# A change to a kernel

A Trainium2 kernel in Tile for eight cores. Each change is traced through the code before it is run; then its result is given, and at the end why.

## The inputs

From the reference program:

~~~python
kernel_name = 'mk_rec_standalone_d1_rec_r8_a6d737'
~~~

The reference program's inputs, by name, type and shape, before any split over the cores:

~~~text
r_x: bfloat16 [1024, 50, 300]
r_label_embedding: bfloat16 [1024, 200, 300]
L0_rec_w1: bfloat16 [300, 8]
L0_rec_b1: bfloat16 [8]
L0_rec_w2: bfloat16 [8, 1]
L0_rec_w3: bfloat16 [300, 8]
L0_rec_b3: bfloat16 [8]
L0_rec_w4: bfloat16 [8, 1]
L0_rec_w5: bfloat16 [600, 300]
L0_rec_b5: bfloat16 [300]
L0_rec_w6: bfloat16 [300, 300]
L0_rec_b6: bfloat16 [300]
L0_rec_w7: bfloat16 [44850, 300]
L0_rec_b7: bfloat16 [300]
L0_rec_w8: bfloat16 [600, 300]
L0_rec_b8: bfloat16 [300]
L0_rec_v: bfloat16 [300, 4]
~~~

## The kernel

This version passes the check below.

~~~python
import numpy as np
import ml_dtypes
import concourse.bass as bass
from concourse import mybir
from concourse.masks import make_identity
dt = mybir.dt
BF = dt.bfloat16
F32 = dt.float32
OP = mybir.AluOpType
AF = mybir.ActivationFunctionType
AX = mybir.AxisListType
S8 = ("core_a", "core_b", "hbm")
GROUPS = [list(range(8))]
E = 300
T, R = 6, 8
PAD = -4294967295.0
NT, NA, NP = 9, 4, 12
PIECES = ((0, 4), (4, 7), (7, 8))
def input_shard_spec():
    return {"r_x": (S8, None, None), "r_label_embedding": (S8, None, None)}
def _tables():
    blocks = []
    for jb in range(38):
        lo, hi = 1 + R * jb, min(R * jb + R, 299)
        j0 = min(lo, 292)
        for ib in range(50):
            i0 = T * ib
            if i0 >= hi:
                continue
            blocks.append((i0, j0, lo, hi))
    assert len(blocks) <= 1024
    idx = np.zeros((8, 128, 2 + T), np.int32)
    msk = np.zeros((8, 128, T, R), np.float32)
    for n in range(1024):
        c, p = n % 8, n // 8
        i0, j0, lo, hi = blocks[n] if n < len(blocks) else (0, 1, 1, 0)
        idx[c, p, 0], idx[c, p, 1] = i0, j0
        for a in range(T):
            i = i0 + a
            idx[c, p, 2 + a] = i * (599 - i) // 2 + j0 - i - 1
            for t in range(R):
                j = j0 + t
                if lo <= j <= hi and i < j:
                    msk[c, p, a, t] = 1.0
    assert idx.min() >= 0 and idx[:, :, 2:].max() + R <= 44850
    return idx, msk
def kernel(tc, ins, outs):
    nc = tc.nc
    x, lab, w7 = ins["r_x"], ins["r_label_embedding"], ins["L0_rec_w7"]
    W = {k: ins["L0_rec_" + k] for k in ("w1", "b1", "w2", "w3", "b3", "w4", "w5", "b5", "w6", "b6", "b7", "w8", "b8", "v")}
    idx_np, msk_np = _tables()
    idx_d = nc.inline_tensor(idx_np, name="pair_idx")
    msk_d = nc.inline_tensor(msk_np, name="pair_msk")
    cst = np.zeros((128, 128 + 128), np.float32)
    for p in range(128):
        cst[p, (p % 16) * 8:(p % 16) * 8 + 8] = 1.0
        cst[p, 128 + (p % 8) * 16 + p // 8] = 1.0
    cst_d = nc.inline_tensor(cst.astype(ml_dtypes.bfloat16), name="sel_cst")
    bm_np = np.zeros((100, 2), np.float32)
    bm_np[:50, 0] = 1.0
    bm_np[50:, 1] = 1.0
    bm_d = nc.inline_tensor(bm_np, name="half_msk")
    hdr = [nc.dram_tensor(f"h_all{q}", [E, 256], BF) for q in range(4)]
    with (
        tc.sbuf_pool(name="const", bufs=1) as cp,
        tc.sbuf_pool(name="work", bufs=2) as wk,
        tc.psum_pool(name="ps", bufs=1) as pp,
    ):
        mine = [cp.tile([16, hi - lo, 200], BF, name=f"mine{lo}") for lo, hi in PIECES]
        every = [nc.dram_tensor(f"res_all{lo}", [8, hi - lo, 16, 200], BF) for lo, hi in PIECES]
        frs = [cp.tile([128, E], BF, name=f"fr{s}") for s in range(8)]
        with (
            tc.collective(
                replica_groups=GROUPS,
                shared_outs=[h[:, :] for h in hdr] + [f[:] for f in frs] + [e[:, :, :, :] for e in every],
                sems=12 + len(PIECES),
            ) as cc,
            tc.manual_schedule(),
        ):
            _body(tc, nc, cc, cp, wk, pp, x, lab, w7, W, idx_d, msk_d, cst_d, bm_d, hdr, mine, every, frs, outs)
def _body(tc, nc, cc, cp, wk, pp, x, lab, w7, W, idx_d, msk_d, cst_d, bm_d, hdr, mine, every, frs, outs):
    V, A, G, P, SP = nc.vector, nc.scalar, nc.gpsimd, nc.tensor, nc.sync
    big = lambda nm: wk.tile([128, 25, E], BF, name=nm, tag="big", bufs=4)
    def psum(shape, dtype, nm, tag="mm", bufs=3):
        return pp.tile(shape, dtype, name=nm, tag=tag, bufs=bufs)
    xq = []
    def load_x(q, parts):
        xt = big(f"xt{q}")[0:100, 0:16, :]
        for lo, hi in parts:
            SP.dma_start(out=xt[:, lo:hi, :], in_=x[32 * q + 2 * lo:32 * q + 2 * hi].rearrange("(g t) n e -> (t n) g e", t=2))
        xq.append(xt)
    load_x(0, ((0, 8), (8, 16)))
    pid = A.partition_id()
    it = cp.tile([128, 2 + T], dt.int32, name="it")
    A.dma_start(out=it[:], in_=idx_d[bass.ds(pid, 1), :, :].rearrange("a p n -> (a p) n"))
    w13 = cp.tile([100, 2, 3, 8], BF, name="w13")
    w24 = cp.tile([8, 2], BF, name="w24")
    b13 = cp.tile([8, 2], BF, name="b13")
    with nc.allow_non_contiguous_dma(reason="small weights"):
        for h, (a, b) in enumerate((("w1", "w2"), ("w3", "w4"))):
            A.dma_start(out=w13[:, h], in_=W[a][:, :].rearrange("(c p) t -> p c t", p=100))
            A.dma_start(out=w24[:, h:h + 1], in_=W[b][:, :])
            A.dma_start(out=b13[:, h:h + 1], in_=W["b1" if h == 0 else "b3"][:].rearrange("(t o) -> t o", o=1))
    load_x(1, ((0, 16),))
    w5 = cp.tile([100, 6, E], BF, name="w5")
    SP.dma_start(out=w5[:], in_=W["w5"][:, :].rearrange("(c p) e -> p c e", p=100))
    load_x(2, ((0, 16),))
    load_x(3, ((0, 16),))
    bm = cp.tile([100, 2], F32, name="bm")
    SP.dma_start(out=bm[:], in_=bm_d[:, :])
    br = cp.tile([9, 100], BF, name="br")
    for k, b in enumerate(("b5", "b6", "b7")):
        SP.dma_start(out=br[3 * k:3 * k + 3, :], in_=W[b][:].rearrange("(c e) -> c e", c=3))
    mk = cp.tile([128, T, R], F32, name="mk")
    pid2 = SP.partition_id()
    SP.dma_start(out=mk[:], in_=msk_d[bass.ds(pid2, 1), :, :, :].rearrange("a p n m -> (a p) n m"))
    cs = cp.tile([128, 256], BF, name="cs")
    SP.dma_start(out=cs[:], in_=cst_d[:, :])
    b8 = cp.tile([1, E], BF, name="b8")
    SP.dma_start(out=b8[:], in_=W["b8"][:].rearrange("(o e) -> o e", o=1))
    w6 = cp.tile([100, 3, E], BF, name="w6")
    SP.dma_start(out=w6[:], in_=W["w6"][:, :].rearrange("(c p) e -> p c e", p=100))
    w8 = cp.tile([100, 6, E], BF, name="w8")
    SP.dma_start(out=w8[:], in_=W["w8"][:, :].rearrange("(c p) e -> p c e", p=100))
    sel = cs[:, 0:128]
    gat = cs[:, 128:256].rearrange("p (g b) -> p g b", g=8)
    lts = []
    def load_label(s_):
        lt = big(f"lt{s_}")
        for lo, hi in ((0, 13), (13, 25)):
            SP.dma_start(out=lt[:, lo:hi, :], in_=lab[16 * s_:16 * (s_ + 1), :, :].rearrange("b (g k) u -> (b g) k u", g=8)[:, lo:hi, :])
        lts.append(lt)
    warm = cp.tile([128, 512], BF, name="warm")
    V.memset(warm[:], 0.0)
    ones = cp.tile([1, 128], BF, name="ones")
    V.memset(ones[:], 1.0)
    ident = cp.tile([128, 128], BF, name="ident")
    make_identity(nc, ident[:])
    idf = cp.tile([100, 100], F32, name="idf")
    make_identity(nc, idf[:])
    tl = cp.tile([1, 8], F32, name="tl")
    A.activation(tl[:], ones[0:1, 0:8], AF.Exp)
    pw_ = psum([128, 512], F32, "pwarm", "res", 1)
    for _ in range(9):
        P.matmul(pw_[:], lhsT=warm[:, 0:128], rhs=warm[:], start=True, stop=True)
    pbds = [cp.tile([100, 4, 144], BF, name=f"pbd{q}") for q in range(4)]
    for q in range(4):
        G.memset(pbds[q][:], 0.0)
    vi = cp.tile([128, T * 4], BF, name="vi")
    vj = cp.tile([128, R * 4], BF, name="vj")
    off = lambda k: bass.IndirectOffsetOnAxis(ap=it[:, k:k + 1], axis=0)
    G.indirect_dma_start(out=vi[:], out_offset=None, in_=W["v"][:, :], in_offset=off(0))
    G.indirect_dma_start(out=vj[:], out_offset=None, in_=W["v"][:, :], in_offset=off(1))
    wt = [cp.tile([128, R, E], BF, name=f"wt{a}") for a in range(T)]
    for a in range(T):
        G.indirect_dma_start(out=wt[a][:].rearrange("p r e -> p (r e)"), out_offset=None, in_=w7[:, :], in_offset=off(2 + a))
    gp = cp.tile([128, T, R, 4], F32, name="gp")
    vj4 = vj[:].rearrange("p (r c) -> p r c", c=4)
    for a in range(T):
        G.tensor_tensor(out=gp[:, a], in0=vj4, in1=vi[:, None, a * 4:(a + 1) * 4].to_broadcast([128, R, 4]), op=OP.mult)
    sela = cp.tile([128, 128, 8], BF, name="sela")
    G.tensor_copy(sela[:], ident[:, :, None].to_broadcast([128, 128, 8]))
    gg = cp.tile([128, T, R], F32, name="gg")
    def pair_g():
        V.tensor_reduce(out=gg[:], in_=gp[:], axis=AX.X, op=OP.add)
        V.tensor_tensor(out=gg[:], in0=gg[:], in1=mk[:], op=OP.mult)
    def scale(a, eng):
        for t in range(R):
            if (2 if t in (2, 6) else 1 if t == 4 else 0) != eng:
                continue
            o, sc = wt[a][:, t, :], gg[:, a, t:t + 1]
            if eng == 2:
                G.tensor_scalar(o, o, sc, None, op0=OP.mult)
            elif eng == 1:
                A.activation(o, o, AF.Copy, scale=sc)
            else:
                V.tensor_scalar(o, o, sc, None, op0=OP.mult)
    wab = cp.tile([100, 3, 2, 2], BF, name="wab")
    bz = cp.tile([32, 1], F32, name="bz")
    bT = cp.tile([100, 9], F32, name="bT")
    def score_weights():
        pm = psum([128, 512], F32, "pm")
        wT = cp.tile([8, 2, E], BF, name="wT")
        for h in range(2):
            pw = psum([8, 3, 100], BF, "pw", "acc", 2)
            for c in range(3):
                P.transpose(pw[:, c, :], w13[:, h, c, :], ident[0:100, 0:100])
            V.tensor_copy(wT[:, h, :].rearrange("t (c e) -> t c e", c=3), pw[:])
        b13x = cp.tile([8, 2, 2, 16], BF, name="b13x")
        V.memset(b13x[:], 0.0)
        for h in range(2):
            V.tensor_copy(b13x[:, h, h, :], b13[:, h:h + 1].to_broadcast([8, 16]))
        for h in range(2):
            for c in range(3):
                P.matmul(pm[0:100, h * 3 + c:h * 3 + c + 1], lhsT=wT[:, h, c * 100:(c + 1) * 100], rhs=w24[:, h:h + 1], start=True, stop=True)
        for h in range(2):
            P.matmul(pm[0:32, 8:9], lhsT=b13x[:, h].rearrange("t a b -> t (a b)"), rhs=w24[:, h:h + 1], start=(h == 0), stop=(h == 1))
        pmv = pm[0:100, 0:6].rearrange("p (h c) -> p c h", c=3)
        V.tensor_copy(wab[:, :, :, 0], pmv)
        V.tensor_tensor(out=wab[:, :, :, 1], in0=pmv, in1=wab[:, :, :, 0], op=OP.subtract)
        V.tensor_copy(bz[:], pm[0:32, 8:9])
    def bias_T():
        pbt = psum([100, 9], BF, "pbt")
        P.transpose(pbt[:], br[:], ident[0:9, 0:9])
        V.tensor_copy(bT[:], pbt[:])
    st = {}
    def tr(u):
        q, hf = u // 2, u % 2
        out = []
        for c in range(3):
            pt = psum([100, 8, 100], BF, "pt", "tp", 2)
            for g in range(8):
                P.transpose(pt[:, g, :], xq[q][:, 8 * hf + g, c * 100:(c + 1) * 100], ident[0:100, 0:100])
            xT = wk.tile([100, 8, 100], BF, name="xT", bufs=6)
            if c == 1:
                V.tensor_copy(xT[:], pt[:])
            else:
                A.copy(xT[:], pt[:])
            out.append(xT)
        st["xT", u] = out
    def score(u):
        q, hf = u // 2, u % 2
        if hf == 0:
            st["sc", q] = psum([100, 16, 2, 2], F32, "sc")
        sc = st["sc", q]
        for g in range(8):
            for c in range(3):
                P.matmul(sc[:, 8 * hf + g], lhsT=st["xT", u][c][:, g, :], rhs=wab[:, c].rearrange("p h l -> p (h l)"), start=(c == 0), stop=(c == 2))
    def mask_ops(q):
        xu = xq[q].bitcast(dt.uint16)
        m1 = wk.tile([100, 16, 150], dt.uint16, name="m1", tag="prod")
        for h in range(2):
            g = slice(8 * h, 8 * h + 8)
            V.tensor_tensor(out=m1[:, g], in0=xu[:, g, 0:150], in1=xu[:, g, 150:300], op=OP.bitwise_or)
            yield
        m2 = wk.tile([100, 16, 76], dt.uint16, name="m2", bufs=1)
        V.tensor_tensor(out=m2[:], in0=m1[:, :, 0:76], in1=m1[:, :, 74:150], op=OP.bitwise_or)
        yield
        m3 = wk.tile([100, 16, 38], dt.uint16, name="m3", bufs=1)
        V.tensor_tensor(out=m3[:], in0=m2[:, :, 0:38], in1=m2[:, :, 38:76], op=OP.bitwise_or)
        m4 = wk.tile([100, 16, 20], dt.uint16, name="m4", bufs=1)
        V.tensor_tensor(out=m4[:], in0=m3[:, :, 0:20], in1=m3[:, :, 18:38], op=OP.bitwise_or)
        yield
        V.tensor_scalar(m4[:], m4[:], 0x7FFF, None, op0=OP.bitwise_and)
        am = wk.tile([100, 16], F32, name="am", bufs=1)
        V.tensor_reduce(out=am[:], in_=m4[:], axis=AX.X, op=OP.max)
        zz = wk.tile([100, 2, 2, 16], F32, name="zz")
        st["zz", q] = zz
        live = wk.tile([100, 16], F32, name="live")
        V.tensor_scalar(live[:], am[:], 0.0, None, op0=OP.is_gt)
        V.tensor_scalar(zz[:, 1], live[:, None, :].to_broadcast([100, 2, 16]), -1.0, -PAD, op0=OP.add, op1=OP.mult)
        yield
    def step(gen, n=1):
        for _ in range(n):
            next(gen, None)
    def zsum(q):
        V.tensor_reduce(out=st["zz", q][:, 0].rearrange("p h g -> p g h"), in_=st["sc", q][:], axis=AX.X, op=OP.add)
    def z1(q):
        zz = st["zz", q]
        zt = psum([32, 2, 100], F32, "zt")
        for k in range(2):
            P.transpose(zt[:, k, :], zz[:, k].rearrange("p h g -> p (h g)"), idf[:])
        s = wk.tile([32, 100], F32, name="s")
        A.activation(s[:], zt[:, 0, :], AF.Exp, bias=bz[:])
        V.scalar_tensor_tensor(out=s[:], in0=zt[:, 1, :], scalar=0.0, in1=s[:], op0=OP.is_equal, op1=OP.mult)
        V.tensor_tensor(out=s[:], in0=s[:], in1=zt[:, 1, :], op=OP.add)
        nm = wk.tile([32, 2], F32, name="nm")
        V.tensor_reduce(out=nm[:], in_=s[:].rearrange("p (t n) -> p t n", t=2), axis=AX.X, op=OP.max, negate=True)
        pe = wk.tile([32, 2, 50], F32, name="pe")
        sm = wk.tile([32, 2], F32, name="sm")
        for t in range(2):
            A.activation(pe[:, t, :], s[:, t * 50:(t + 1) * 50], AF.Exp, bias=nm[:, t:t + 1], accum_out=sm[:, t:t + 1])
        st["pe", q] = pe, sm
    def z2(q):
        pe, sm = st["pe", q]
        rs = wk.tile([32, 2], F32, name="rs")
        V.reciprocal(rs[:], sm[:])
        pb = wk.tile([32, 2, 50], BF, name="pb")
        V.tensor_tensor(out=pb[:], in0=pe[:], in1=rs[:, :, None].to_broadcast([32, 2, 50]), op=OP.mult)
        ptr = psum([100, 2, 16], BF, "ptr")
        P.transpose(ptr[:].rearrange("p h g -> p (h g)"), pb[:].rearrange("p t n -> p (t n)"), ident[0:32, 0:32])
        pv = pbds[q][:].rearrange("p j (i x) -> p j i x", x=36)
        for t in range(2):
            V.tensor_scalar(pv[:, :, :, 2 * t:2 * t + 2], ptr[:].rearrange("p h (j i) -> p j i h", j=4), bm[:, t:t + 1], None, op0=OP.mult)
    def pool_q(q):
        pq = psum([128, E], F32, "pq", "acc", 2)
        for i in range(4):
            for j in range(4):
                P.matmul(pq[32 * j:32 * j + 32, :], lhsT=pbds[q][:, j, 32 * i:32 * i + 32], rhs=xq[q][:, 4 * j + i, :], start=(i == 0), stop=(i == 3), tile_position=(0, 32 * j), skip_group_check=True)
        qs = wk.tile([128, E], BF, name="qs")
        A.copy(qs[:], pq[:])
        st["qs", q] = qs
    def q_tr(q):
        qs = st["qs", q]
        pt = psum([100, 3, 128], BF, "qt")
        for c in range(3):
            P.transpose(pt[:, c, :], qs[:, c * 100:(c + 1) * 100], ident[:])
        qT = wk.tile([100, 2, 3, 32], BF, name="qT")
        pv = pt[:].rearrange("p c (j x) -> p c j x", x=32)[:, :, :, 0:16].rearrange("p c j (y h) -> p h c j y", h=2)
        V.tensor_copy(qT[:, 0].rearrange("p c (j y) -> p c j y", j=4), pv[:, 0])
        A.copy(qT[:, 1].rearrange("p c (j y) -> p c j y", j=4), pv[:, 1])
        st["qT", q] = qT
    hT = cp.tile([100, 3, 128], BF, name="hT")
    def dense_h(q):
        qT = st["qT", q]
        ph = psum([100, 3, 32], F32, "ph")
        for c in range(3):
            for k in range(6):
                P.matmul(ph[:, c, :], lhsT=w5[:, k, c * 100:(c + 1) * 100], rhs=qT[:, k // 3, k % 3, :], start=(k == 0), stop=(k == 5))
        hq = wk.tile([100, 3, 32], BF, name="hq", bufs=4)
        V.tensor_tensor(out=hq[:], in0=ph[:], in1=bT[:, 0:3, None].to_broadcast([100, 3, 32]), op=OP.add)
        inc = cc.remote_dma_broadcast_einops(hdr[q][:, :].rearrange("(c p) (r b) -> c p r b", c=3, r=8), hq[:], remote_sem=cc.sems[q], repeat="R p c b -> S c p R b")
        cc.wait_inc(cc.sems[q], inc, acquire=[hdr[q][:, :]])
        A.copy(hT[:, :, 32 * q:32 * (q + 1)], hq[:])
    hab = {}
    def expand(q):
        ha = wk.tile([128, T, 256], BF, name=f"ha{q}", tag="ha", bufs=2)
        hb = wk.tile([128, R, 256], BF, name=f"hb{q}", tag="hb", bufs=2)
        G.indirect_dma_start(out=ha[:].rearrange("p t b -> p (t b)"), out_offset=None, in_=hdr[q][:, :], in_offset=off(0))
        G.indirect_dma_start(out=hb[:].rearrange("p t b -> p (t b)"), out_offset=None, in_=hdr[q][:, :], in_offset=off(1))
        hab[q] = ha, hb
    tr(0)
    tr(1)
    score_weights()
    m = mask_ops(0)
    step(m, 5)
    score(0)
    tr(2)
    score(1)
    zsum(0)
    tr(3)
    z1(0)
    m = mask_ops(1)
    step(m, 2)
    score(2)
    tr(4)
    z2(0)
    step(m, 3)
    bias_T()
    score(3)
    zsum(1)
    pool_q(0)
    tr(5)
    z1(1)
    q_tr(0)
    m = mask_ops(2)
    step(m, 2)
    score(4)
    dense_h(0)
    tr(6)
    z2(1)
    step(m, 3)
    score(5)
    zsum(2)
    pool_q(1)
    tr(7)
    z1(2)
    q_tr(1)
    pair_g()
    for a in (0, 1):
        scale(a, 2)
    m = mask_ops(3)
    step(m, 2)
    score(6)
    dense_h(1)
    for a in (2, 3):
        scale(a, 2)
    step(m, 3)
    z2(2)
    score(7)
    zsum(3)
    pool_q(2)
    z1(3)
    q_tr(2)
    for a in (0, 1, 2):
        scale(a, 0)
        scale(a, 1)
    dense_h(2)
    expand(0)
    z2(3)
    pool_q(3)
    for a in (3, 4):
        scale(a, 0)
        scale(a, 1)
    q_tr(3)
    for a in (4, 5):
        scale(a, 2)
    dense_h(3)
    for a in (5,):
        scale(a, 0)
        scale(a, 1)
    expand(1)
    for s_ in range(4):
        load_label(s_)
    xas = {}
    def make_xa(s_, a):
        q, hf = s_ // 2, s_ % 2
        ha, hb = hab[q]
        xa = wk.tile([128, R, 128], BF, name="xa", bufs=12)
        bv = hb[:].rearrange("p t (r f b) -> p t r f b", r=8, f=2)[:, :, :, hf, :]
        av = ha[:].rearrange("p t (r f b) -> p t r f b", r=8, f=2)[:, :, :, hf, :]
        V.tensor_tensor(out=xa[:].rearrange("p t (r b) -> p t r b", r=8), in0=bv, in1=av[:, a:a + 1].to_broadcast([128, R, 8, 16]), op=OP.mult)
        xas[s_, a] = xa
    def cross_mm(s_, a):
        if a == 0:
            st["pf", s_] = psum([128, E], F32, "pf", "acc", 2)
        for t in range(R):
            P.matmul(st["pf", s_][:], lhsT=xas[s_, a][:, t, :], rhs=wt[a][:, t, :], start=(a == 0 and t == 0), stop=(a == T - 1 and t == R - 1))
    def send_f(s_):
        fs = wk.tile([128, E], BF, name="fs")
        A.copy(fs[:], st["pf", s_][:])
        sem = cc.sems[4 + s_]
        inc = cc.remote_dma_broadcast_einops(frs[s_][:], fs[:], remote_sem=sem, rearrange="R (S b) e -> S (R b) e")
        cc.wait_inc(sem, inc, acquire=[frs[s_][:]])
    base = cp.tile([128, E], BF, name="base")
    def make_base():
        f6 = cp.tile([100, 3, 128], BF, name="f6")
        pf6 = psum([100, 3, 128], F32, "pf6")
        for c in range(3):
            for k in range(3):
                P.matmul(pf6[:, c, :], lhsT=w6[:, k, c * 100:(c + 1) * 100], rhs=hT[:, k, :], start=(k == 0), stop=(k == 2))
        V.tensor_tensor(out=f6[:], in0=pf6[:], in1=bT[:, 3:6, None].to_broadcast([100, 3, 128]), op=OP.add)
        bTb = cp.tile([100, 3], BF, name="bTb")
        V.tensor_copy(bTb[:], bT[:, 6:9])
        pbo = psum([1, E], F32, "pbo")
        for c in range(3):
            P.matmul(pbo[:], lhsT=bTb[:, c:c + 1], rhs=w8[:, 3 + c, :], start=(c == 0), stop=(c == 2))
        bo = cp.tile([1, E], BF, name="bo")
        V.tensor_tensor(out=bo[:], in0=pbo[:], in1=b8[:], op=OP.add)
        pb = psum([128, E], F32, "pbase")
        for c in range(3):
            P.matmul(pb[:], lhsT=f6[:, c, :], rhs=w8[:, c, :], start=(c == 0), stop=False)
        P.matmul(pb[:], lhsT=ones[:], rhs=bo[:], start=False, stop=True)
        A.copy(base[:], pb[:])
    def out8_a(s_):
        pT = psum([100, 3, 128], F32, "pT")
        for c in range(3):
            P.matmul(pT[:, c, :], lhsT=frs[s_][:, c * 100:(c + 1) * 100], rhs=sel, start=True, stop=True)
        f7 = wk.tile([100, 3, 128], BF, name="f7")
        A.copy(f7[:], pT[:])
        st["f7", s_] = f7
    def out8_b(s_):
        f7 = st["f7", s_]
        po = psum([128, E], F32, "po")
        P.matmul(po[:], lhsT=sela[:, 16 * s_:16 * s_ + 16, :].rearrange("p b g -> p (b g)"), rhs=base[:], start=True, stop=False)
        for c in range(3):
            P.matmul(po[:], lhsT=f7[:, c, :], rhs=w8[:, 3 + c, :], start=False, stop=(c == 2))
        ob = wk.tile([128, E], BF, name="ob")
        A.copy(ob[:], po[:])
        st["ob", s_] = ob
        st["rr", s_] = wk.tile([128, 25], F32, name="rr")
        st["prod", s_] = wk.tile([128, NA + NP, E], BF, name="prod", tag="prod")
    def lab_pool(s_):
        lt, ob, prod = lts[s_], st["ob", s_], st["prod", s_]
        for k in range(NA, NA + NP, 2):
            G.tensor_tensor(out=prod[:, k:k + 2, :], in0=lt[:, k:k + 2, :], in1=ob[:, None, :].to_broadcast([128, 2, E]), op=OP.mult)
    def lab_mul(s_):
        lt, ob, prod = lts[s_], st["ob", s_], st["prod", s_]
        V.tensor_tensor(out=prod[:, 0:NA, :], in0=lt[:, 0:NA, :], in1=ob[:, None, :].to_broadcast([128, NA, E]), op=OP.mult)
    def lab_ttr(s_, lo, hi):
        lt, ob, rr = lts[s_], st["ob", s_], st["rr", s_]
        for k in range(lo, hi):
            junk = wk.tile([128, E], BF, name="junk")
            V.tensor_tensor_reduce(out=junk[:], in0=lt[:, k, :], in1=ob[:], scale=1.0, scalar=0.0, op0=OP.mult, op1=OP.add, accum_out=rr[:, k:k + 1])
    def lab_acc(s_, lo, hi):
        prod, rr = st["prod", s_], st["rr", s_]
        for k in range(lo, hi):
            junk2 = wk.tile([128, E], BF, name="junk2")
            A.activation(junk2[:], prod[:, k, :], AF.Copy, accum_out=rr[:, k:k + 1])
    def finish_lab(s_):
        rb = wk.tile([128, 25], BF, name="rb")
        V.tensor_copy(rb[:], st["rr", s_][:])
        pres = psum([16, 200], F32, "pres", "res", 1)
        for g in range(8):
            P.matmul(pres[:, g * 25:(g + 1) * 25], lhsT=gat[:, g, :], rhs=rb[:], start=True, stop=True)
        for i, (lo, hi) in enumerate(PIECES):
            if lo <= s_ < hi:
                A.copy(mine[i][:, s_ - lo, :], pres[:])
            if s_ == hi - 1:
                sem = cc.sems[12 + i]
                inc = cc.remote_dma_broadcast_einops(every[i][:, :, :, :], mine[i][:], remote_sem=sem, repeat="R p s f -> S R s p f")
                cc.wait_inc(sem, inc, acquire=[every[i][:, :, :, :]])
                SP.dma_start(out=outs[0][:, :].rearrange("(r s p) k -> r s (p k)", p=16, s=8)[:, lo:hi, :], in_=every[i][:, :, :, :].rearrange("r s p k -> r s (p k)"))
    NK = NA + NP
    for a in range(T):
        make_xa(0, a)
    for s_ in range(8):
        nx = s_ + 1 < 8
        for a in range(T):
            cross_mm(s_, a)
            if nx and a < 3:
                make_xa(s_ + 1, 2 * a)
                make_xa(s_ + 1, 2 * a + 1)
            if a == 0 and s_ >= 2:
                lab_acc(s_ - 2, 10, 13)
            if a == 1 and s_ >= 2:
                lab_acc(s_ - 2, 13, NK)
                finish_lab(s_ - 2)
                if s_ + 2 < 8:
                    load_label(s_ + 2)
            if a == 2 and s_ == 0:
                make_base()
            if a == 2 and s_ >= 1:
                out8_a(s_ - 1)
            if a == 3 and s_ >= 1:
                out8_b(s_ - 1)
                lab_mul(s_ - 1)
                lab_pool(s_ - 1)
                lab_ttr(s_ - 1, NK, 25)
        if s_ in (1, 3):
            expand(s_ // 2 + 2)
        if s_ >= 1:
            lab_acc(s_ - 1, 0, 10)
        send_f(s_)
    lab_acc(6, 10, NK)
    finish_lab(6)
    out8_a(7)
    out8_b(7)
    lab_mul(7)
    lab_pool(7)
    lab_ttr(7, NK, 25)
    lab_acc(7, 0, NK)
    finish_lab(7)
~~~

## The check

Each version is built for the chip and then run in the instruction-level simulator with its race detector on. The run must end, and the outputs must be finite and agree with the reference within bounds. A version can fail by a data race, a semaphore race, a deadlock, NaN or inf, wrong values, a read of memory that it has not written, or a refusal by the build. The simulator fills memory that was never written with NaN and refuses most reads of bytes that still belong to an earlier tile. Tile gives a tile its slot at its first write; tiles of one tag take their slots in the order in which the code first writes them, while other ready work may be reordered; a deadlock over slots is found when the kernel is built. The race detector takes semaphore waits and drains, with what follows from them, as order. Queue order serves between TensorE's matmuls and transposes, except in the row-tile case below; on another engine it does not order a compute instruction's write after an earlier compute instruction's read, whatever the distance. It also counts as data races, when nothing orders them, two engines on one PSUM bank and 32-partition quadrant, reads included; two matmuls from different row tiles of one tiling mode into one bank and quadrant; and two Pool instructions in which different Q7 cores both read or both write the same 16 partitions, the cores being counted from each operand's start partition. A wait on an engine's compute instruction covers its earlier compute instructions. Most reads of SBUF or PSUM bytes last written under another tensor's name are refused, padding included.

## Change 1, to the kernel above

~~~diff
--- before.py
+++ after.py
@@ -14,7 +14,7 @@
 E = 300
 T, R = 6, 8
 PAD = -4294967295.0
-NT, NA, NP = 9, 4, 12
+SPLIT = [(4, 12)] * 7 + [(5, 5)]
 PIECES = ((0, 4), (4, 7), (7, 8))
 def input_shard_spec():
     return {"r_x": (S8, None, None), "r_label_embedding": (S8, None, None)}
@@ -60,7 +60,7 @@
     bm_np[:50, 0] = 1.0
     bm_np[50:, 1] = 1.0
     bm_d = nc.inline_tensor(bm_np, name="half_msk")
-    hdr = [nc.dram_tensor(f"h_all{q}", [E, 256], BF) for q in range(4)]
+    hdr = [nc.dram_tensor(f"h_all{q}", [E, 512], BF) for q in range(2)]
     with (
         tc.sbuf_pool(name="const", bufs=1) as cp,
         tc.sbuf_pool(name="work", bufs=2) as wk,
@@ -73,7 +73,7 @@
             tc.collective(
                 replica_groups=GROUPS,
                 shared_outs=[h[:, :] for h in hdr] + [f[:] for f in frs] + [e[:, :, :, :] for e in every],
-                sems=12 + len(PIECES),
+                sems=10 + len(PIECES),
             ) as cc,
             tc.manual_schedule(),
         ):
@@ -102,8 +102,8 @@
             A.dma_start(out=w24[:, h:h + 1], in_=W[b][:, :])
             A.dma_start(out=b13[:, h:h + 1], in_=W["b1" if h == 0 else "b3"][:].rearrange("(t o) -> t o", o=1))
     load_x(1, ((0, 16),))
-    w5 = cp.tile([100, 6, E], BF, name="w5")
-    SP.dma_start(out=w5[:], in_=W["w5"][:, :].rearrange("(c p) e -> p c e", p=100))
+    w5 = cp.tile([100, 6 * E + 28], BF, name="w5")
+    SP.dma_start(out=w5[:, 0:6 * E].rearrange("p (c e) -> p c e", c=6), in_=W["w5"][:, :].rearrange("(c p) e -> p c e", p=100))
     load_x(2, ((0, 16),))
     load_x(3, ((0, 16),))
     bm = cp.tile([100, 2], F32, name="bm")
@@ -138,13 +138,17 @@
     make_identity(nc, ident[:])
     idf = cp.tile([100, 100], F32, name="idf")
     make_identity(nc, idf[:])
+    V.memset(w5[:, 6 * E:], 0.0)
+    xTs = [cp.tile([100, 828], BF, name=f"xT{k}") for k in range(6)]
+    for xT in xTs:
+        V.memset(xT[:, 800:], 0.0)
     tl = cp.tile([1, 8], F32, name="tl")
     A.activation(tl[:], ones[0:1, 0:8], AF.Exp)
     pw_ = psum([128, 512], F32, "pwarm", "res", 1)
     for _ in range(9):
         P.matmul(pw_[:], lhsT=warm[:, 0:128], rhs=warm[:], start=True, stop=True)
-    pbds = [cp.tile([100, 4, 144], BF, name=f"pbd{q}") for q in range(4)]
-    for q in range(4):
+    pbds = [cp.tile([100, 4, 288], BF, name=f"pbd{q}") for q in range(2)]
+    for q in range(2):
         G.memset(pbds[q][:], 0.0)
     vi = cp.tile([128, T * 4], BF, name="vi")
     vj = cp.tile([128, R * 4], BF, name="vj")
@@ -152,8 +156,10 @@
     G.indirect_dma_start(out=vi[:], out_offset=None, in_=W["v"][:, :], in_offset=off(0))
     G.indirect_dma_start(out=vj[:], out_offset=None, in_=W["v"][:, :], in_offset=off(1))
     wt = [cp.tile([128, R, E], BF, name=f"wt{a}") for a in range(T)]
-    for a in range(T):
+    def load_w7(a):
         G.indirect_dma_start(out=wt[a][:].rearrange("p r e -> p (r e)"), out_offset=None, in_=w7[:, :], in_offset=off(2 + a))
+    for a in range(4):
+        load_w7(a)
     gp = cp.tile([128, T, R, 4], F32, name="gp")
     vj4 = vj[:].rearrange("p (r c) -> p r c", c=4)
     for a in range(T):
@@ -166,7 +172,7 @@
         V.tensor_tensor(out=gg[:], in0=gg[:], in1=mk[:], op=OP.mult)
     def scale(a, eng):
         for t in range(R):
-            if (2 if t in (2, 6) else 1 if t == 4 else 0) != eng:
+            if (2 if t == 6 else 1 if t == 4 else 0) != eng:
                 continue
             o, sc = wt[a][:, t, :], gg[:, a, t:t + 1]
             if eng == 2:
@@ -176,7 +182,7 @@
             else:
                 V.tensor_scalar(o, o, sc, None, op0=OP.mult)
     wab = cp.tile([100, 3, 2, 2], BF, name="wab")
-    bz = cp.tile([32, 1], F32, name="bz")
+    bz = cp.tile([64, 1], F32, name="bz")
     bT = cp.tile([100, 9], F32, name="bT")
     def score_weights():
         pm = psum([128, 512], F32, "pm")
@@ -186,19 +192,19 @@
             for c in range(3):
                 P.transpose(pw[:, c, :], w13[:, h, c, :], ident[0:100, 0:100])
             V.tensor_copy(wT[:, h, :].rearrange("t (c e) -> t c e", c=3), pw[:])
-        b13x = cp.tile([8, 2, 2, 16], BF, name="b13x")
+        b13x = cp.tile([8, 2, 2, 32], BF, name="b13x")
         V.memset(b13x[:], 0.0)
         for h in range(2):
-            V.tensor_copy(b13x[:, h, h, :], b13[:, h:h + 1].to_broadcast([8, 16]))
+            V.tensor_copy(b13x[:, h, h, :], b13[:, h:h + 1].to_broadcast([8, 32]))
         for h in range(2):
             for c in range(3):
                 P.matmul(pm[0:100, h * 3 + c:h * 3 + c + 1], lhsT=wT[:, h, c * 100:(c + 1) * 100], rhs=w24[:, h:h + 1], start=True, stop=True)
         for h in range(2):
-            P.matmul(pm[0:32, 8:9], lhsT=b13x[:, h].rearrange("t a b -> t (a b)"), rhs=w24[:, h:h + 1], start=(h == 0), stop=(h == 1))
+            P.matmul(pm[0:64, 8:9], lhsT=b13x[:, h].rearrange("t a b -> t (a b)"), rhs=w24[:, h:h + 1], start=(h == 0), stop=(h == 1))
         pmv = pm[0:100, 0:6].rearrange("p (h c) -> p c h", c=3)
         V.tensor_copy(wab[:, :, :, 0], pmv)
         V.tensor_tensor(out=wab[:, :, :, 1], in0=pmv, in1=wab[:, :, :, 0], op=OP.subtract)
-        V.tensor_copy(bz[:], pm[0:32, 8:9])
+        V.tensor_copy(bz[:], pm[0:64, 8:9])
     def bias_T():
         pbt = psum([100, 9], BF, "pbt")
         P.transpose(pbt[:], br[:], ident[0:9, 0:9])
@@ -206,87 +212,90 @@
     st = {}
     def tr(u):
         q, hf = u // 2, u % 2
-        out = []
         for c in range(3):
             pt = psum([100, 8, 100], BF, "pt", "tp", 2)
             for g in range(8):
                 P.transpose(pt[:, g, :], xq[q][:, 8 * hf + g, c * 100:(c + 1) * 100], ident[0:100, 0:100])
-            xT = wk.tile([100, 8, 100], BF, name="xT", bufs=6)
-            if c == 1:
-                V.tensor_copy(xT[:], pt[:])
+            xT = xTs[3 * hf + c][:, 0:800].rearrange("p (g m) -> p g m", g=8)
+            if c == 1 and hf == 0:
+                V.tensor_copy(xT, pt[:])
             else:
-                A.copy(xT[:], pt[:])
-            out.append(xT)
-        st["xT", u] = out
+                A.copy(xT, pt[:])
     def score(u):
-        q, hf = u // 2, u % 2
-        if hf == 0:
-            st["sc", q] = psum([100, 16, 2, 2], F32, "sc")
-        sc = st["sc", q]
+        if u % 4 == 0:
+            st["sc", u // 4] = psum([128, 32, 2, 2], F32, "sc")
+        sc = st["sc", u // 4]
         for g in range(8):
             for c in range(3):
-                P.matmul(sc[:, 8 * hf + g], lhsT=st["xT", u][c][:, g, :], rhs=wab[:, c].rearrange("p h l -> p (h l)"), start=(c == 0), stop=(c == 2))
+                P.matmul(sc[:, 8 * (u % 4) + g], lhsT=xTs[3 * (u % 2) + c][:, g * 100:g * 100 + 128], rhs=wab[:, c].rearrange("p h l -> p (h l)"), start=(c == 0), stop=(c == 2))
     def mask_ops(q):
         xu = xq[q].bitcast(dt.uint16)
-        m1 = wk.tile([100, 16, 150], dt.uint16, name="m1", tag="prod")
-        for h in range(2):
-            g = slice(8 * h, 8 * h + 8)
-            V.tensor_tensor(out=m1[:, g], in0=xu[:, g, 0:150], in1=xu[:, g, 150:300], op=OP.bitwise_or)
-            yield
-        m2 = wk.tile([100, 16, 76], dt.uint16, name="m2", bufs=1)
-        V.tensor_tensor(out=m2[:], in0=m1[:, :, 0:76], in1=m1[:, :, 74:150], op=OP.bitwise_or)
-        yield
-        m3 = wk.tile([100, 16, 38], dt.uint16, name="m3", bufs=1)
-        V.tensor_tensor(out=m3[:], in0=m2[:, :, 0:38], in1=m2[:, :, 38:76], op=OP.bitwise_or)
-        m4 = wk.tile([100, 16, 20], dt.uint16, name="m4", bufs=1)
-        V.tensor_tensor(out=m4[:], in0=m3[:, :, 0:20], in1=m3[:, :, 18:38], op=OP.bitwise_or)
-        yield
-        V.tensor_scalar(m4[:], m4[:], 0x7FFF, None, op0=OP.bitwise_and)
-        am = wk.tile([100, 16], F32, name="am", bufs=1)
-        V.tensor_reduce(out=am[:], in_=m4[:], axis=AX.X, op=OP.max)
-        zz = wk.tile([100, 2, 2, 16], F32, name="zz")
-        st["zz", q] = zz
-        live = wk.tile([100, 16], F32, name="live")
-        V.tensor_scalar(live[:], am[:], 0.0, None, op0=OP.is_gt)
-        V.tensor_scalar(zz[:, 1], live[:, None, :].to_broadcast([100, 2, 16]), -1.0, -PAD, op0=OP.add, op1=OP.mult)
+        if q % 2 == 0:
+            st["am", q // 2] = wk.tile([100, 32], F32, name="am")
+            st["zz", q // 2] = wk.tile([100, 2, 2, 32], F32, name="zz")
+        am, zz = st["am", q // 2], st["zz", q // 2]
+        mm = wk.tile([100, 16, 284], dt.uint16, name="mm", tag="prod")
+        flat = mm[:].rearrange("p g n -> p (g n)")
+        m1, m2, m3, m4 = [flat[:, 16 * o:16 * (o + n)].rearrange("p (g n) -> p g n", g=16) for o, n in ((0, 150), (150, 76), (226, 38), (264, 20))]
+        V.tensor_tensor(out=m1, in0=xu[:, :, 0:150], in1=xu[:, :, 150:300], op=OP.bitwise_or)
+        yield
+        V.tensor_tensor(out=m2, in0=m1[:, :, 0:76], in1=m1[:, :, 74:150], op=OP.bitwise_or)
+        yield
+        V.tensor_tensor(out=m3, in0=m2[:, :, 0:38], in1=m2[:, :, 38:76], op=OP.bitwise_or)
+        yield
+        V.tensor_tensor(out=m4, in0=m3[:, :, 0:20], in1=m3[:, :, 18:38], op=OP.bitwise_or)
+        yield
+        V.tensor_scalar(m4, m4, 0x7FFF, None, op0=OP.bitwise_and)
+        yield
+        V.tensor_reduce(out=am[:, 16 * (q % 2):16 * (q % 2) + 16], in_=m4, axis=AX.X, op=OP.max)
+        yield
+        if q % 2 == 1:
+            V.tensor_scalar(zz[:, 1], am[:, None, :].to_broadcast([100, 2, 32]), 0.0, PAD, op0=OP.is_equal, op1=OP.mult)
         yield
     def step(gen, n=1):
         for _ in range(n):
             next(gen, None)
     def zsum(q):
-        V.tensor_reduce(out=st["zz", q][:, 0].rearrange("p h g -> p g h"), in_=st["sc", q][:], axis=AX.X, op=OP.add)
-    def z1(q):
+        V.tensor_reduce(out=st["zz", q][:, 0].rearrange("p h g -> p g h"), in_=st["sc", q][0:100], axis=AX.X, op=OP.add)
+    def z0(q):
         zz = st["zz", q]
-        zt = psum([32, 2, 100], F32, "zt")
+        zt = psum([64, 2, 100], F32, "zt")
         for k in range(2):
             P.transpose(zt[:, k, :], zz[:, k].rearrange("p h g -> p (h g)"), idf[:])
-        s = wk.tile([32, 100], F32, name="s")
+        s = wk.tile([64, 100], F32, name="s")
         A.activation(s[:], zt[:, 0, :], AF.Exp, bias=bz[:])
-        V.scalar_tensor_tensor(out=s[:], in0=zt[:, 1, :], scalar=0.0, in1=s[:], op0=OP.is_equal, op1=OP.mult)
-        V.tensor_tensor(out=s[:], in0=s[:], in1=zt[:, 1, :], op=OP.add)
-        nm = wk.tile([32, 2], F32, name="nm")
-        V.tensor_reduce(out=nm[:], in_=s[:].rearrange("p (t n) -> p t n", t=2), axis=AX.X, op=OP.max, negate=True)
-        pe = wk.tile([32, 2, 50], F32, name="pe")
-        sm = wk.tile([32, 2], F32, name="sm")
+        st["s", q] = s, zt
+    def z1(q):
+        s, zt = st["s", q]
+        s2 = wk.tile([64, 2, 50], F32, name="s2")
+        nm = wk.tile([64, 2], F32, name="nm")
         for t in range(2):
-            A.activation(pe[:, t, :], s[:, t * 50:(t + 1) * 50], AF.Exp, bias=nm[:, t:t + 1], accum_out=sm[:, t:t + 1])
+            V.tensor_tensor_reduce(out=s2[:, t], in0=zt[:, 1, 50 * t:50 * t + 50], in1=s[:, 50 * t:50 * t + 50], scale=-1.0, scalar=3.0e38, op0=OP.add, op1=OP.min, accum_out=nm[:, t:t + 1])
+        pe = wk.tile([64, 2, 50], F32, name="pe")
+        sm = wk.tile([64, 2], F32, name="sm")
+        for t in range(2):
+            A.activation(pe[:, t, :], s2[:, t], AF.Exp, scale=-1.0, bias=nm[:, t:t + 1], accum_out=sm[:, t:t + 1])
         st["pe", q] = pe, sm
     def z2(q):
         pe, sm = st["pe", q]
-        rs = wk.tile([32, 2], F32, name="rs")
+        rs = wk.tile([64, 2], F32, name="rs")
         V.reciprocal(rs[:], sm[:])
-        pb = wk.tile([32, 2, 50], BF, name="pb")
-        V.tensor_tensor(out=pb[:], in0=pe[:], in1=rs[:, :, None].to_broadcast([32, 2, 50]), op=OP.mult)
-        ptr = psum([100, 2, 16], BF, "ptr")
-        P.transpose(ptr[:].rearrange("p h g -> p (h g)"), pb[:].rearrange("p t n -> p (t n)"), ident[0:32, 0:32])
+        pb = wk.tile([64, 2, 50], BF, name="pb")
+        V.tensor_tensor(out=pb[:], in0=pe[:], in1=rs[:, :, None].to_broadcast([64, 2, 50]), op=OP.mult)
+        st["pb", q] = pb
+    def z3(q):
+        pb = st["pb", q]
+        ptr = psum([100, 2, 32], BF, "ptr")
+        P.transpose(ptr[:].rearrange("p h g -> p (h g)"), pb[:].rearrange("p t n -> p (t n)"), ident[0:64, 0:64])
         pv = pbds[q][:].rearrange("p j (i x) -> p j i x", x=36)
         for t in range(2):
             V.tensor_scalar(pv[:, :, :, 2 * t:2 * t + 2], ptr[:].rearrange("p h (j i) -> p j i h", j=4), bm[:, t:t + 1], None, op0=OP.mult)
     def pool_q(q):
         pq = psum([128, E], F32, "pq", "acc", 2)
-        for i in range(4):
+        for i in range(8):
             for j in range(4):
-                P.matmul(pq[32 * j:32 * j + 32, :], lhsT=pbds[q][:, j, 32 * i:32 * i + 32], rhs=xq[q][:, 4 * j + i, :], start=(i == 0), stop=(i == 3), tile_position=(0, 32 * j), skip_group_check=True)
+                g = 8 * j + i
+                P.matmul(pq[32 * j:32 * j + 32, :], lhsT=pbds[q][:, j, 32 * i:32 * i + 32], rhs=xq[2 * q + g // 16][:, g % 16, :], start=(i == 0), stop=(i == 7), tile_position=(0, 32 * j), skip_group_check=True)
         qs = wk.tile([128, E], BF, name="qs")
         A.copy(qs[:], pq[:])
         st["qs", q] = qs
@@ -295,110 +304,100 @@
         pt = psum([100, 3, 128], BF, "qt")
         for c in range(3):
             P.transpose(pt[:, c, :], qs[:, c * 100:(c + 1) * 100], ident[:])
-        qT = wk.tile([100, 2, 3, 32], BF, name="qT")
-        pv = pt[:].rearrange("p c (j x) -> p c j x", x=32)[:, :, :, 0:16].rearrange("p c j (y h) -> p h c j y", h=2)
-        V.tensor_copy(qT[:, 0].rearrange("p c (j y) -> p c j y", j=4), pv[:, 0])
-        A.copy(qT[:, 1].rearrange("p c (j y) -> p c j y", j=4), pv[:, 1])
+        qT = wk.tile([100, 2, 3, 64], BF, name="qT")
+        pv = pt[:].rearrange("p c (b h) -> p h c b", h=2)
+        V.tensor_copy(qT[:, 0], pv[:, 0])
+        A.copy(qT[:, 1], pv[:, 1])
         st["qT", q] = qT
     hT = cp.tile([100, 3, 128], BF, name="hT")
     def dense_h(q):
         qT = st["qT", q]
-        ph = psum([100, 3, 32], F32, "ph")
+        ph = psum([128, 3, 64], F32, "ph")
         for c in range(3):
             for k in range(6):
-                P.matmul(ph[:, c, :], lhsT=w5[:, k, c * 100:(c + 1) * 100], rhs=qT[:, k // 3, k % 3, :], start=(k == 0), stop=(k == 5))
-        hq = wk.tile([100, 3, 32], BF, name="hq", bufs=4)
-        V.tensor_tensor(out=hq[:], in0=ph[:], in1=bT[:, 0:3, None].to_broadcast([100, 3, 32]), op=OP.add)
+                P.matmul(ph[:, c, :], lhsT=w5[:, k * E + c * 100:k * E + c * 100 + 128], rhs=qT[:, k // 3, k % 3, :], start=(k == 0), stop=(k == 5))
+        hq = wk.tile([100, 3, 64], BF, name="hq")
+        V.tensor_tensor(out=hq[:], in0=ph[0:100], in1=bT[:, 0:3, None].to_broadcast([100, 3, 64]), op=OP.add)
         inc = cc.remote_dma_broadcast_einops(hdr[q][:, :].rearrange("(c p) (r b) -> c p r b", c=3, r=8), hq[:], remote_sem=cc.sems[q], repeat="R p c b -> S c p R b")
         cc.wait_inc(cc.sems[q], inc, acquire=[hdr[q][:, :]])
-        A.copy(hT[:, :, 32 * q:32 * (q + 1)], hq[:])
+        A.copy(hT[:, :, 64 * q:64 * (q + 1)], hq[:])
     hab = {}
     def expand(q):
-        ha = wk.tile([128, T, 256], BF, name=f"ha{q}", tag="ha", bufs=2)
-        hb = wk.tile([128, R, 256], BF, name=f"hb{q}", tag="hb", bufs=2)
+        ha = cp.tile([128, T, 512], BF, name=f"ha{q}")
+        hb = cp.tile([128, R, 512], BF, name=f"hb{q}")
         G.indirect_dma_start(out=ha[:].rearrange("p t b -> p (t b)"), out_offset=None, in_=hdr[q][:, :], in_offset=off(0))
         G.indirect_dma_start(out=hb[:].rearrange("p t b -> p (t b)"), out_offset=None, in_=hdr[q][:, :], in_offset=off(1))
         hab[q] = ha, hb
+    ms = [mask_ops(q) for q in range(4)]
     tr(0)
+    step(ms[0], 2)
     tr(1)
     score_weights()
-    m = mask_ops(0)
-    step(m, 5)
+    step(ms[0], 5)
     score(0)
     tr(2)
+    step(ms[1], 2)
     score(1)
-    zsum(0)
     tr(3)
-    z1(0)
-    m = mask_ops(1)
-    step(m, 2)
+    step(ms[1], 5)
     score(2)
     tr(4)
+    step(ms[2], 1)
+    score(3)
+    zsum(0)
+    tr(5)
+    z0(0)
+    step(ms[2], 1)
+    z1(0)
+    step(ms[2], 2)
+    score(4)
     z2(0)
-    step(m, 3)
+    tr(6)
+    step(ms[2], 3)
     bias_T()
-    score(3)
+    z3(0)
+    score(5)
+    step(ms[3], 2)
+    pool_q(0)
+    tr(7)
+    q_tr(0)
+    step(ms[3], 5)
+    score(6)
+    dense_h(0)
+    score(7)
     zsum(1)
-    pool_q(0)
-    tr(5)
+    z0(1)
     z1(1)
-    q_tr(0)
-    m = mask_ops(2)
-    step(m, 2)
-    score(4)
-    dense_h(0)
-    tr(6)
+    pair_g()
+    scale(0, 0)
     z2(1)
-    step(m, 3)
-    score(5)
-    zsum(2)
+    scale(0, 1)
+    z3(1)
     pool_q(1)
-    tr(7)
-    z1(2)
+    scale(1, 0)
+    scale(1, 1)
     q_tr(1)
-    pair_g()
-    for a in (0, 1):
+    expand(0)
+    load_w7(4)
+    load_w7(5)
+    for a in range(4):
         scale(a, 2)
-    m = mask_ops(3)
-    step(m, 2)
-    score(6)
     dense_h(1)
     for a in (2, 3):
-        scale(a, 2)
-    step(m, 3)
-    z2(2)
-    score(7)
-    zsum(3)
-    pool_q(2)
-    z1(3)
-    q_tr(2)
-    for a in (0, 1, 2):
         scale(a, 0)
         scale(a, 1)
-    dense_h(2)
-    expand(0)
-    z2(3)
-    pool_q(3)
-    for a in (3, 4):
-        scale(a, 0)
-        scale(a, 1)
-    q_tr(3)
-    for a in (4, 5):
-        scale(a, 2)
-    dense_h(3)
-    for a in (5,):
-        scale(a, 0)
-        scale(a, 1)
+    scale(4, 2)
     expand(1)
+    scale(5, 2)
     for s_ in range(4):
         load_label(s_)
     xas = {}
     def make_xa(s_, a):
-        q, hf = s_ // 2, s_ % 2
+        q, hf = s_ // 4, s_ % 4
         ha, hb = hab[q]
-        xa = wk.tile([128, R, 128], BF, name="xa", bufs=12)
-        bv = hb[:].rearrange("p t (r f b) -> p t r f b", r=8, f=2)[:, :, :, hf, :]
-        av = ha[:].rearrange("p t (r f b) -> p t r f b", r=8, f=2)[:, :, :, hf, :]
+        xa = wk.tile([128, R, 128], BF, name="xa", bufs=8)
+        bv = hb[:].rearrange("p t (r f b) -> p t r f b", r=8, f=4)[:, :, :, hf, :]
+        av = ha[:].rearrange("p t (r f b) -> p t r f b", r=8, f=4)[:, :, :, hf, :]
         V.tensor_tensor(out=xa[:].rearrange("p t (r b) -> p t r b", r=8), in0=bv, in1=av[:, a:a + 1].to_broadcast([128, R, 8, 16]), op=OP.mult)
         xas[s_, a] = xa
     def cross_mm(s_, a):
@@ -409,7 +408,7 @@
     def send_f(s_):
         fs = wk.tile([128, E], BF, name="fs")
         A.copy(fs[:], st["pf", s_][:])
-        sem = cc.sems[4 + s_]
+        sem = cc.sems[2 + s_]
         inc = cc.remote_dma_broadcast_einops(frs[s_][:], fs[:], remote_sem=sem, rearrange="R (S b) e -> S (R b) e")
         cc.wait_inc(sem, inc, acquire=[frs[s_][:]])
     base = cp.tile([128, E], BF, name="base")
@@ -448,18 +447,21 @@
         ob = wk.tile([128, E], BF, name="ob")
         A.copy(ob[:], po[:])
         st["ob", s_] = ob
-        st["rr", s_] = wk.tile([128, 25], F32, name="rr")
-        st["prod", s_] = wk.tile([128, NA + NP, E], BF, name="prod", tag="prod")
+        st["rr", s_] = wk.tile([128, 25], F32, name="rr", bufs=4)
+        st["prod", s_] = wk.tile([128, 16, E], BF, name="prod", tag="prod")
     def lab_pool(s_):
         lt, ob, prod = lts[s_], st["ob", s_], st["prod", s_]
+        NA, NP = SPLIT[s_]
         for k in range(NA, NA + NP, 2):
-            G.tensor_tensor(out=prod[:, k:k + 2, :], in0=lt[:, k:k + 2, :], in1=ob[:, None, :].to_broadcast([128, 2, E]), op=OP.mult)
+            n = min(2, NA + NP - k)
+            G.tensor_tensor(out=prod[:, k:k + n, :], in0=lt[:, k:k + n, :], in1=ob[:, None, :].to_broadcast([128, n, E]), op=OP.mult)
     def lab_mul(s_):
         lt, ob, prod = lts[s_], st["ob", s_], st["prod", s_]
+        NA = SPLIT[s_][0]
         V.tensor_tensor(out=prod[:, 0:NA, :], in0=lt[:, 0:NA, :], in1=ob[:, None, :].to_broadcast([128, NA, E]), op=OP.mult)
     def lab_ttr(s_, lo, hi):
         lt, ob, rr = lts[s_], st["ob", s_], st["rr", s_]
-        for k in range(lo, hi):
+        for k in range(25 - hi, 25 - lo):
             junk = wk.tile([128, E], BF, name="junk")
             V.tensor_tensor_reduce(out=junk[:], in0=lt[:, k, :], in1=ob[:], scale=1.0, scalar=0.0, op0=OP.mult, op1=OP.add, accum_out=rr[:, k:k + 1])
     def lab_acc(s_, lo, hi):
@@ -477,47 +479,58 @@
             if lo <= s_ < hi:
                 A.copy(mine[i][:, s_ - lo, :], pres[:])
             if s_ == hi - 1:
-                sem = cc.sems[12 + i]
+                sem = cc.sems[10 + i]
                 inc = cc.remote_dma_broadcast_einops(every[i][:, :, :, :], mine[i][:], remote_sem=sem, repeat="R p s f -> S R s p f")
                 cc.wait_inc(sem, inc, acquire=[every[i][:, :, :, :]])
                 SP.dma_start(out=outs[0][:, :].rearrange("(r s p) k -> r s (p k)", p=16, s=8)[:, lo:hi, :], in_=every[i][:, :, :, :].rearrange("r s p k -> r s (p k)"))
-    NK = NA + NP
     for a in range(T):
         make_xa(0, a)
+        if a == 2:
+            scale(4, 0)
+            scale(4, 1)
+        if a == 3:
+            scale(5, 0)
+            scale(5, 1)
     for s_ in range(8):
         nx = s_ + 1 < 8
         for a in range(T):
             cross_mm(s_, a)
+            if a == 0:
+                if s_ >= 3:
+                    finish_lab(s_ - 3)
+                if s_ >= 2:
+                    lab_ttr(s_ - 2, 6, 9)
+                    lab_acc(s_ - 2, 4, 10)
             if nx and a < 3:
                 make_xa(s_ + 1, 2 * a)
                 make_xa(s_ + 1, 2 * a + 1)
-            if a == 0 and s_ >= 2:
-                lab_acc(s_ - 2, 10, 13)
-            if a == 1 and s_ >= 2:
-                lab_acc(s_ - 2, 13, NK)
-                finish_lab(s_ - 2)
-                if s_ + 2 < 8:
-                    load_label(s_ + 2)
             if a == 2 and s_ == 0:
                 make_base()
             if a == 2 and s_ >= 1:
                 out8_a(s_ - 1)
+                if s_ >= 2:
+                    lab_acc(s_ - 2, 10, 13)
             if a == 3 and s_ >= 1:
                 out8_b(s_ - 1)
+                if s_ >= 2:
+                    lab_acc(s_ - 2, 13, 16)
+                    if s_ + 2 < 8:
+                        load_label(s_ + 2)
                 lab_mul(s_ - 1)
                 lab_pool(s_ - 1)
-                lab_ttr(s_ - 1, NK, 25)
-        if s_ in (1, 3):
-            expand(s_ // 2 + 2)
-        if s_ >= 1:
-            lab_acc(s_ - 1, 0, 10)
+                lab_ttr(s_ - 1, 0, 6)
+                lab_acc(s_ - 1, 0, 4)
         send_f(s_)
-    lab_acc(6, 10, NK)
-    finish_lab(6)
+    finish_lab(5)
+    lab_ttr(6, 6, 9)
+    lab_acc(6, 4, 8)
     out8_a(7)
+    lab_acc(6, 8, 10)
     out8_b(7)
     lab_mul(7)
     lab_pool(7)
-    lab_ttr(7, NK, 25)
-    lab_acc(7, 0, NK)
+    lab_ttr(7, 0, 15)
+    lab_acc(6, 10, 16)
+    finish_lab(6)
+    lab_acc(7, 0, 10)
     finish_lab(7)
~~~

### Trace

**Step 1. The diff, hunk by hunk.**
- `SPLIT` replaces `NA`, `NP`: columns per label block.
- `hdr`: four [300,256] become two [300,512]. Semaphores: 12+3 become 10+3.
- `w5` is flat, 1828 wide, with a tail memset. Six `xT` become constant tiles of 828.
- `pbds`: two of [100,4,288]. `load_w7` is split 4 + 2.
- `scale`: t=2 moves from Pool to Vector. `bz` widens to 64 rows, `b13x` to 64 columns per h.
- `tr`, `score`, `mask_ops`, `z0..z3`, `pool_q`, `q_tr`, `dense_h`: 64 batches per q in `z0..z3`, `pool_q`, `q_tr` and `dense_h`, scores over M=128; `mm` uses tag `prod`.
- `expand` uses constant tiles; `xa` drops from 12 slots to 8.
- Label work is re-sequenced; `rr` has 4 slots.

**Step 2. Padded weights.** Are unwritten bytes read? `xTs[...][:, g*100:g*100+128]` with g=0 reads 0..127, with g=7 reads 700..827. `tr` writes 0..799 and `V.memset(xT[:, 800:], 0.0)` writes the rest under the same name. For `w5`, k=5, c=2 reads 1700..1827, and 1800..1827 is memset. The extra output rows 100..127 are not read: `st["sc", q][0:100]` and `ph[0:100]`. `tr(2)` rewrites `xTs[0..2]` after `score(0)` is issued; Tile tracks that write after read.

**Step 3. Mask generator.** There are seven yields. ms[0]: 2+5; ms[1]: 2+5; ms[2]: 1+1+2+3; ms[3]: 2+5. All reach seven. Regions 0-150, 150-226, 226-264, 264-284 (times 16) are disjoint. `am` columns 0..15 come from even q, 16..31 from odd q, and the seventh step of odd q writes `zz[:, 1]` as (am==0)*PAD, before `z0`. The old form gave the same 0 or PAD.

**Step 4. Softmax.** s2 = -(zt1+s), with `scale=-1.0`; the min from 3.0e38 gives nm = -max. Then `AF.Exp` with scale -1 gives exp(zt1+s-max), as before. A dead entry is -2^32 plus an ordinary exp, which rounds back to -2^32 for small exps, so an all-dead row stays uniform. Each Vector op has one PSUM input. Could ScalarE and VectorE meet on the bank of `zt`? The Vector op reads `s`, which ScalarE's read of `zt` produces, so the order follows from data.

**Step 5. Pooling indices.** `pbds` position 36i+2t+h in window 32i..32i+31 is row 4i+2t+h; at i=7 that is 28..31. The neighbouring diagonals lie outside: for i-1 the offset is 4i-36, negative at i=7; for i+1 it is at least 36. Output row = 32j+4i+2t+h = 2(2g+t)+h with g=8j+i, matching `"p c (b h) -> p h c b"`. Input `xq[2*q + g//16][:, g % 16]` is right at g=0, 15, 16, 31. Column tiles j share a bank but occupy different quadrants, so each `start=(i == 0)` clears only its own; the Trainium skill's PSUM page gives clearing by bank and quadrant.

**Step 6. Exchange and semaphores.** 512 = 8*64. `sems[0..1]`, `sems[2..9]`, `sems[10..12]` are disjoint, 13 in all. `make_xa` takes q=s//4, f=s%4, b=16: s=5 is columns 16..31 of q=1 in each rank, agreeing with `hT` at 64q. Gathers reach row 293+... at most 299 for both offsets, as `_tables` bounds them.

**Step 7. PSUM slots in `mm` (3).** `sc` for q=1 is first written at `score(4)` and lives to `zsum(1)`. Meanwhile `pbt`, `ptr`, `qt`, `ph` pass through. If slots rotated strictly, `qt` would want the slot of `sc`. Slots come from a free pool, however, and each of these is released by its own copy; two free slots suffice. Banks: 3+2+1+2 = 8.

**Step 8. SBUF bytes, each tile rounded to 32.** Constants: exchange tiles 3232+4864; small loads, w5, w6, w8 and identities bring 20960; xTs 9984 → 30944; pbds 4608 → 35552; vi, vj 128; wt 28800 → 64480; gp, sela, gg 3008 → 67488; wab, bz, bT, wT, b13x, hT → 69856; ha, hb 28672 → 98528; base, f6, bTb, bo → 100544. Work: big 60032, prod 19200, xa 16384 → 95616; am to rs → 99584; pb, qs, qT, hq → 103552; fs, f7, ob, rr → 108032; junks and rb → 110592. Sum 211136, against about 208 KiB. It fits with about 1,700 to spare, if nothing unseen is allocated.

**Step 9. Eight `xa` slots.** Six are made first. In trip s, after `cross_mm(s,0)` two more make 8. After `cross_mm(s,1)` the total is 10 with two releases. After `cross_mm(s,2)`, `xa(s+1,4)` is the eleventh and takes the third release; `xa(s+1,5)` is the twelfth and needs `cross_mm(s,3)`, issued later in the code. For s=4, the PE work in between is `out8_a(3)`, which needs no Vector result from behind that write, so it resolves. For s=0 it is `make_base`: its matmuls need `f6`, `bTb`, `bo` from Vector, written after `make_xa(1,5)`, and `cross_mm(0,3)` follows them on PE. With both queues pinned to code order this is a cycle. Tile, however, pins only first writes of one tag; other ready work may move. `f6` depends on `pf6`, not on `xa`, so it can go ahead, as can `cross_mm(0,3)`. What `tc.manual_schedule()` forbids is not printed. This remains the main risk.

**Step 10. Scaling.** Pool now has t=6, Vector t=2. `scale(a,0/1)`: 0, 1, then 2, 3, then 4, 5 inside the `make_xa(0, a)` loop; `scale(a,2)`: 0..3, 4, 5. Every (a,t) is scaled once, before its `cross_mm`, after its `load_w7`.

**Step 11. Label columns.** For s<7: products 0..15; `lab_ttr(0,6)` is k=19..24, `lab_ttr(6,9)` is 16..18; accumulations 0-4, 4-10, 10-13, 13-16. For s=6, the tail runs 4-8, 8-10, 10-16. For s=7: products 0..9 (Pool k=5,7,9 with n=2,2,1), ttr k=10..24, accumulations 0-10. All 25 columns of `rr` are written before `finish_lab`.

Slots: `prod(s-1)` at trip s needs `prod(s-3)`, finished a trip earlier. `ob` likewise, its last read being `lab_ttr(s-2,6,9)` at a=0. `rr` holds at most two. `load_label(4)` at s=2, a=3 follows the last read of `lts[0]`. `finish_lab` covers 0..4 in the loop, then 5, 6, 7; pieces go out at 3, 6, 7.

**Step 12. Weighing.** Indices, coverage, masks and semaphores agree. Two tight spots remain: about 1,700 spare bytes, and the twelfth `xa` around `make_base`, where only strict code order would deadlock. The riskiest new read is the 128-wide slice of `xTs`, closed by `V.memset(xT[:, 800:], 0.0)`. The forecast is a pass, with a slot deadlock as the alternative.

Verdict before the run: it passes the check (chance of passing: 72 in 100).

### Result

The version deadlocked.

~~~text
concourse.bass_interp.DeadlockException: Deadlock detected!
Tile lt4_1303 (needed by I-1304, InstDMACopy from kernel.py::131) is waiting for a slot of tag 'big' of pool 'work' (bufs=4); all of that tag's slots are held by lt0_976, lt1_979, lt2_982, lt3_985.
Tile xa_1050 (needed by I-1051, InstTensorTensor from kernel.py::401) is waiting for a slot of tag 'xa' (without tag= or offset=, a tile's tag is its name) of pool 'work' (bufs=8); all of that tag's slots are held by xa_1002, xa_1011, xa_1013, xa_1024, xa_1026, xa_1036, xa_1038, xa_1048.
If the tiles on a line above must be live at the same time, raise bufs= for their tag or give some of them another tag.
Core 0, ins I-1063, InstTensorTensor from kernel.py::421 deadlocked waiting for instruction I-1051, InstTensorTensor from kernel.py::401 to start in instruction I-1063
Core 0, ins I-1065, InstTensorCopy from kernel.py::423 deadlocked waiting for instruction I-1063, InstTensorTensor from kernel.py::421 to start in instruction I-1065
Core 0, ins I-1067, InstMatmult from kernel.py::426 deadlocked waiting for instruction I-1065, InstTensorCopy from kernel.py::423 to complete in instruction I-1067
Core 0, ins I-1068, InstMatmult from kernel.py::426 deadlocked waiting for instruction I-1065, InstTensorCopy from kernel.py::423 to complete in instruction I-1068
Core 0, ins I-1068, InstMatmult from kernel.py::426 deadlocked waiting for instruction I-1067, InstMatmult from kernel.py::426 to start in instruction I-1068
Core 0, ins I-1069, InstMatmult from kernel.py::426 deadlocked waiting for instruction I-1068, InstMatmult from kernel.py::426 to start in instruction I-1069
Core 0, ins I-1071, InstTensorTensor from kernel.py::428 deadlocked waiting for instruction I-1069, InstMatmult from kernel.py::426 to complete in instruction I-1071
Core 0, ins I-1071, InstTensorTensor from kernel.py::428 deadlocked waiting for instruction I-1065, InstTensorCopy from kernel.py::423 to start in instruction I-1071
[cut]
~~~

## Trying a fix

Step 9 found this fault: xa_1050 is its twelfth `xa`, xa(1,5); xa_1002 to xa_1048 fill all eight slots. Vector's I-1063 (`f6`) queues behind I-1051, and PE's I-1067 needs I-1065 (`bTb`). Moving `make_base` behind `cross_mm(0,3)` breaks the cycle; a ninth slot exceeds step 8's spare.

~~~diff
--- before.py
+++ after.py
@@ -505,5 +505,5 @@
                 make_xa(s_ + 1, 2 * a)
                 make_xa(s_ + 1, 2 * a + 1)
-            if a == 2 and s_ == 0:
+            if a == 3 and s_ == 0:
                 make_base()
             if a == 2 and s_ >= 1:
~~~

TensorE now reaches `cross_mm(0, 3)` without a Vector result from behind xa(1,5), so the slot of xa(0,3) comes free. In later trips only `out8_a` stands there, and it needs ScalarE copies of earlier trips and the exchange. `base` is still written before `out8_b(0)`, and no bytes are added. The wait of lt4_1303 should clear with it. The remaining risk is a race or wrong values that the deadlock hid. Chance of passing: 84 in 100.

The patched version passed the check.

The run confirms that moving `make_base` behind `cross_mm(0, 3)` ends the deadlock, the wait of `lt4_1303` included, and that it hid no second fault that the check detects; the patched version was not run on a chip. It cures the fault and keeps the eight `xa` slots. It gives up issuing the `make_base` matmuls between `cross_mm(0, 2)` and `cross_mm(0, 3)`. Calling `make_base` before the pair `make_xa(1, 4)` and `make_xa(1, 5)` would likewise break the cycle.

## Why change 1 failed

The deciding rule, shown by the "to start" edges and consistent with `tc.manual_schedule()`, is that each engine keeps code order in this kernel. A blocked first write therefore holds everything behind it on its engine, including work that another engine needs before it can release the slot. Before the change `bufs=12` held all twelve tiles that are written by the end of the `make_xa` calls of trip 0, so no release was needed ahead of `make_base`.

On a chip. The build stops while the instructions are being ordered, so no program exists and nothing reaches a chip.

The trace in hindsight. Step 9 built the right cycle and then dismissed it: "`f6` depends on `pf6`, not on `xa`, so it can go ahead, as can `cross_mm(0,3)`." It assumed that other ready work could overtake a blocked instruction on its engine. The printed `tc.manual_schedule()` encloses `_body`, and the kernel hand-interleaves every engine's work, which points to code order per engine. Under that order the count already made in step 9 is a certain deadlock, not a risk.

The step also let `cross_mm(0, 3)` move ahead, although it had just written that the matmuls of `make_base` need `bTb` and that `cross_mm(0,3)` follows them on TensorE. Its finding that s=4 resolves could not save the version, since trip 0 is the one with `make_base`.

Step 7 holds: the message blames no PSUM tag, and the patched version keeps those lines and passes.

To carry over. When a tag loses slots in a kernel under `tc.manual_schedule()`, count allocations and releases in code order on each engine, the first trip included, and check that the instruction releasing the needed slot does not stand behind work queued after the blocked write.
